# A change to a kernel

A Trainium2 kernel in raw Bass. Each change is traced through the code before it is run; then its result is given, and at the end why.

## The inputs

The reference program's inputs, by name, type and shape:

~~~text
L0_attn_x: float32 [16, 512, 256]
L0_attn_c_attn_w: float32 [768, 256]
L0_attn_c_attn_b: float32 [768]
L0_attn_q2l_w: float32 [32, 16]
L0_attn_q2l_b: float32 [32]
L0_attn_kv2l_w: float32 [32, 16]
L0_attn_kv2l_b: float32 [32]
L0_attn_l2o_w: float32 [16, 32]
L0_attn_l2o_b: float32 [16]
L0_attn_wqk_w: float32 [32, 32]
L0_attn_wqk_b: float32 [32]
L0_attn_cproj_w: float32 [256, 256]
L0_attn_cproj_b: float32 [256]
L0_ffn_wg: float32 [64, 256]
L0_ffn_shared_w1: float32 [1536, 256]
L0_ffn_shared_w2: float32 [256, 768]
L0_ffn_expert_w1: float32 [64, 1536, 256]
L0_ffn_expert_w2: float32 [64, 256, 768]
~~~

## The kernel

This version passes the check below. Parts that the changes do not touch are left out, as marked.

~~~python
from contextlib import ExitStack
import numpy as np
import concourse.bass as bass
from concourse import mybir
ALU = mybir.AluOpType
ACT = mybir.ActivationFunctionType
AX = mybir.AxisListType
F32 = mybir.dt.float32
BF16 = mybir.dt.bfloat16
I32 = mybir.dt.int32
P = 128
BATCH, SEQ, C = 16, 512, 256
TOK = BATCH * SEQ
CC = C // P
E, TOPK, CAP, F = 64, 8, 160, 768
FC = F // P
BLK = 512
TPB = BLK // P
NBLK = TOK // BLK
NT = TOK // P
ROW = C + E
GRP = 4
NG = E // GRP
TAIL = CAP - P
NH, HD, L = 16, 16, 32
EPS = 1e-5
FLT_EPS = float(np.finfo(np.float32).eps)
def need(eng, sem, value):
    if isinstance(value, int) and value <= 0:
        return
    eng.wait_ge(sem, value)
# ... lines 32 to 34 left out
    def step(self, instruction):
        instruction.then_inc(self.sem, 1)
        self.n += 1
# ... lines 38 to 49 left out
    for step in (lambda: dve.reciprocal(out[:], std[:]),
                 lambda: dve.tensor_tensor(tmp[:], out[:], out[:], ALU.mult),
                 lambda: dve.tensor_tensor(tmp[:], tmp[:], var[:], ALU.mult),
                 lambda: dve.tensor_scalar(tmp[:], tmp[:], -0.5, 1.5, ALU.mult, ALU.add),
                 lambda: dve.tensor_tensor(out[:], out[:], tmp[:], ALU.mult)):
        st.step(step())
        st.settle()
class Blk:
# ... lines 58 to 60 left out
    def plus(self, k):
        return Blk(self.pair, self.odd + k)
def pairs_loop(nc, eng, n_blocks, body, steps=None):
    body(Blk(0, 0), 2)
    start = steps.n if steps else 0
    body(Blk(0, 1), 2)
    per = 2 * (steps.n - start) if steps else 0
    turns = n_blocks // 2 - 2
    with eng.Fori(1, 1 + turns) as pair:
        if steps:
            steps.loop(pair - 1, per)
        body(Blk(pair, 0), 2)
        body(Blk(pair, 1), 2)
    if steps:
        steps.end_loop(turns)
    body(Blk(n_blocks // 2 - 1, 0), 1)
    body(Blk(n_blocks // 2 - 1, 1), 0)
def token_major(dram, i):
    return dram[bass.ds(i * BLK, BLK), :].rearrange("(t p) n -> p t n", p=P)
def ffn_dense(nc, tag, src, acc, xtab, cumtab, cend_dram, a):
    with ExitStack() as ctx:
        def sb(name, shape, dt=F32):
            return ctx.enter_context(nc.sbuf_tensor(f"{tag}_{name}", shape, dt))
        def sem(name):
            return nc.alloc_semaphore(f"{tag}_{name}")
        ident = sb("ident", [P, P])
        tri_f = sb("tri_f", [P, TPB, BLK])
        tri = sb("tri", [P, TPB, BLK], BF16)
# ... lines 89 to 94 left out
        xT = [sb(f"xT{b}", [P, CC, BLK]) for b in range(2)]
        hT = [sb(f"hT{b}", [P, FC, BLK]) for b in range(2)]
        silu = [sb(f"silu{b}", [P, BLK]) for b in range(2)]
        xout = [sb(f"xout{b}", [P, TPB, C]) for b in range(2)]
        gates_out = [sb(f"gates_out{b}", [P, TPB, E]) for b in range(2)]
        cum_sb = [sb(f"cum{b}", [E, BLK]) for b in range(2)]
# ... lines 101 to 125 left out
        def bank(name):
            return ctx.enter_context(nc.psum_tensor(f"{tag}_{name}", [P, 512], F32))
# ... lines 128 to 159 left out
        with nc.Block() as block:
            @block.sync
            def _(sp):
# ... lines 163 to 186 left out
                def turn(b, more):
                    need(sp, out_ready, 2 * (b.i - 1))
                    sp.dma_start(xres[b.odd][:], token_major(src, b.i)).then_inc(xres_in[b.odd], 16)
                    if more >= 2:
                        load_x(b.plus(2))
                        keep_xln(b.plus(2))
                    if more >= 1:
                        keep_route(b.plus(1))
# ... lines 195 to 202 left out
            def _(pool):
# ... lines 204 to 206 left out
            def _(pe):
# ... lines 208 to 216 left out
                def logits(b):
                    pe.wait_ge(xT_ready, b.i + 1)
                    for t in range(TPB):
                        for c in range(CC):
                            last = pe.matmul(side[0][:, t * E:(t + 1) * E], xT[b.odd][:, c, t * P:(t + 1) * P],
                                             wg_sb[:, c, :], start=(c == 0), stop=(c == CC - 1))
                    last.then_inc(logits_ready, 1)
                def ranks(b):
                    pe.wait_ge(route_ready, b.i + 1)
                    for t in range(TPB):
                        last = pe.matmul(side[1][0:E, t * P:BLK], mask[:, t, :], tri[:, t, t * P:BLK],
                                         start=(t == 0), stop=(t == TPB - 1), skip_group_check=True)
                    last.then_inc(cum_ready, 1)
                def up(b, f):
                    need(pe, h_ready, b.i * FC + f - 1)
                    for half, dst in ((0, up1[f % 2]), (1, up2[f % 2])):
                        for c in range(CC):
                            o = half * F + f * P
                            last = pe.matmul(dst[:], w1[:, c, o:o + P], xT[b.odd][:, c, :],
# ... lines 236 to 254 left out
                def turn(b, more):
                    if more:
                        turn_x(b.plus(1))
                    up(b, 0)
                    if more:
                        logits(b.plus(1))
                    for f in range(1, FC):
                        up(b, f)
                    if more:
                        ranks(b.plus(1))
# ... lines 265 to 267 left out
            def _(act):
# ... lines 269 to 271 left out
                def out_xT(b):
                    act.wait_ge(turned, b.i + 1)
                    act.activation(xT[b.odd][:, 0, :], side[0][:], ACT.Copy)
                    act.activation(xT[b.odd][:, 1, :], side[1][:], ACT.Copy).then_inc(xT_ready, 1)
# ... lines 276 to 286 left out
                def turn(b, more):
                    if more:
                        out_xT(b.plus(1))
                    silus(b, 0)
                    silus(b, 1)
                    if more:
                        exps(b.plus(1))
                    if more >= 2:
                        std_of(b.plus(2))
# ... lines 296 to 299 left out
            def _(dve):
# ... lines 301 to 361 left out
                def cum_out(b):
# ... lines 363 to 367 left out
                    st.step(dve.tensor_copy(carry[:], cum_sb[b.odd][:, BLK - 1:BLK]))
                    dve.tensor_copy(cend[:, bass.ds(b.i * TPB, TPB)],
                                    cum_sb[b.odd][:, P - 1:BLK:P]).then_inc(cum_read, 1)
# ... lines 371 to 392 left out
                def turn(b, more):
                    if more >= 2:
                        ln_stats(b.plus(2))
                    product(b, 0)
                    if more:
                        route_a(b.plus(1))
                    product(b, 1)
                    if more:
                        route_b(b.plus(1))
                    product(b, 2)
                    if more:
                        route_c(b.plus(1))
                    product(b, 3)
                    product(b, 4)
                    if more >= 2:
                        ln_apply(b.plus(2))
                    product(b, 5)
                    if more:
                        cum_out(b.plus(1))
                    out_sum(b)
                pairs_loop(nc, dve, NBLK, turn, st)
def ffn_routed(nc, tag, acc, xtab, cumtab, cend_dram, a):
# ... lines 415 to 417 left out
    with ExitStack() as ctx:
        def sb(name, shape, dt=F32):
            return ctx.enter_context(nc.sbuf_tensor(f"{tag}_{name}", shape, dt))
        def sem(name):
            return nc.alloc_semaphore(f"{tag}_{name}")
        def bank(name):
            return ctx.enter_context(nc.psum_tensor(f"{tag}_{name}", [P, 512], F32))
# ... lines 425 to 446 left out
        xT = sb("xT", [P, CC, GRP, CAP])
# ... lines 448 to 482 left out
        def groups_loop(eng, body, steps=None):
            start = steps.n if steps else 0
            body(0, 2)
            per = steps.n - start if steps else 0
            with eng.Fori(1, NG - 2) as g:
                if steps:
                    steps.loop(g - 1, per)
                body(g, 2)
            if steps:
                steps.end_loop(NG - 3)
            body(NG - 2, 1)
            body(NG - 1, 0)
        with nc.Block() as block:
            @block.sync
            def _(sp):
# ... lines 498 to 512 left out
            def _(pool):
# ... lines 514 to 558 left out
            def _(pe):
# ... lines 560 to 573 left out
                def up(g, k, s):
# ... lines 575 to 580 left out
                    for half, dst in ((0, up1[s]), (1, up2[s])):
                        for j in range(HF):
                            o = half * F + (s * HF + j) * P
                            for c in range(CC):
                                last = pe.matmul(dst[:, j * CAP:(j + 1) * CAP], w1[k][:, c, o:o + P],
                                                 xT[:, c, k, :], start=(c == 0), stop=(c == CC - 1))
# ... lines 587 to 623 left out
            def _(act):
                def out_xT(g):
                    act.wait_ge(turned, 2 * g + 1)
                    for c in range(CC):
                        last = act.activation(xT[:, c, :, 0:P], turn_x[c][:].rearrange("p (k n) -> p k n", k=GRP),
                                              ACT.Copy)
                    last.then_inc(xT_ready, 1)
                def out_xT_tail(g):
                    act.wait_ge(turned, 2 * g + 2)
                    for c in range(CC):
                        last = act.activation(xT[:, c, :, P:CAP],
# ... lines 635 to 664 left out
            def _(dve):
# ... lines 666 to 717 left out
                    x = g * GRP + k
                    dve.wait_ge(silu_ready, 2 * x + s + 1)
                    need(dve, down_ready, x - 1)
                    dve.tensor_tensor(hT[k % 2][:, s * HF:(s + 1) * HF, :],
                                      up1[s][:, 0:HF * CAP].rearrange("p (f n) -> p f n", f=HF),
                                      silu[s][:].rearrange("p (f n) -> p f n", f=HF), ALU.mult).then_inc(h_ready, 1)
                def weigh(g, k):
                    x = g * GRP + k
                    dve.wait_ge(back_ready, x + 1)
                    if k == 0:
                        dve.wait_ge(wy_ready, g + 1)
                    need(dve, y_added, 32 * (x - GRP + 1))
                    st.step(dve.tensor_scalar(y[:, k, :], back[:, 0:C], wy[:, k:k + 1], None, ALU.mult))
                    dve.tensor_scalar(yt[:, k, :], back[0:TAIL, C:2 * C], wyt[:, k:k + 1], None, ALU.mult)\
                       .then_inc(y_ready, 1)
                dve.wait_ge(const_in, 16 * N_CONST)
                tiles_of(0)
                tokens_of(0)
                x_indices(0)
                y_indices(0)
                tiles_of(1)
                tokens_of(1)
                gate_weights(0)
                def turn(g, more):
                    if more >= 1:
                        x_indices(g + 1)
                    product(g, 0, 0)
                    if more >= 2:
                        tiles_of(g + 2)
                    product(g, 0, 1)
                    for k in range(1, GRP):
                        product(g, k, 0)
                        product(g, k, 1)
                        weigh(g, k - 1)
                        if k == 2 and more >= 2:
                            tokens_of(g + 2)
                    weigh(g, GRP - 1)
                    if more >= 1:
                        y_indices(g + 1)
                        gate_weights(g + 1)
                groups_loop(dve, turn, st)
HC = NH // 4
STACK = 3 * L
SHIFT = STACK + 2
# ... lines 762 to 769 stand in the diff
         [("latq", 0), ("latq_s", 0), ("latk", 0), ("latk_s", 0)],
         [("qk", 0), ("latq", 1), ("latq_s", 1), ("max", 12)],
         [("latk", 1), ("latk_s", 1), ("max", 13)],
         [("qk", 1), ("latq", 2), ("latq_s", 2), ("max", 14)],
         [("latk", 2), ("latk_s", 2), ("max", 15)],
         [("qk", 2), ("max", 0), ("max", 1)],
         [("max", 2), ("max", 3)],
         [("max", 4)],
         [("max", 5)],
         [("max", 6), ("max", 7)],
         [("max", 8), ("max", 9)],
         [("max", 10), ("max", 11)],
         [("v", 0), ("v", 1)]]
def read_before(items, n, scalar):
    return sum((name in BY_SCALAR) == scalar for name, _ in items[:n])
def attention(nc, tag, src, dst, a):
    scale = float(np.float32(L ** -0.5))
    FR = mybir.dt.float32r
    with ExitStack() as ctx:
        def sb(name, shape, dt=F32):
            return ctx.enter_context(nc.sbuf_tensor(f"{tag}_{name}", shape, dt))
        def sem(name):
            return nc.alloc_semaphore(f"{tag}_{name}")
        def bank(name):
            return ctx.enter_context(nc.psum_tensor(f"{tag}_{name}", [P, 512], F32))
        ident = sb("ident", [P, P])
        ident_b = sb("ident_b", [P, P], BF16)
        masks_f = sb("masks_f", [P, 2, P])
        masks = sb("masks", [P, 2, P], BF16)
        wqk_in = sb("wqk_in", [P, CC, 2 * C])
        latq_w = sb("latq_w", [P, 2, 2, P])
        latk_w = sb("latk_w", [P, 2, 2, P])
        qk_w = sb("qk_w", [P, P])
        cols = sb("cols", [P, 9])
        cos = sb("cos", [P, BLK])
        sin = sb("sin", [P, BLK])
        kv8 = sb("kv8", [L, P])
        l2o8 = sb("l2o8", [L, P])
        bmask = sb("bmask", [P, P])
        wv = sb("wv", [P, 2, C])
        bv = sb("bv", [P, 2])
        kvb = sb("kvb", [L, 1])
        l2ob = sb("l2ob", [P, C])
        at8 = sb("at8", [P, P])
        wvp = sb("wvp", [P, CC, C])
        bvb = sb("bvb", [P, 2, P])
        kvbb = sb("kvbb", [L, P])
        vbias = sb("vbias", [P, C])
        wp = sb("wp", [P, CC, C])
        pbias = sb("pbias", [P, C])
        xin = sb("xin", [P, TPB, C])
        xres = sb("xres", [P, TPB, C])
        xln = sb("xln", [P, TPB, C])
        xT = sb("xT", [P, CC, BLK])
        qT = sb("qT", [P, CC, BLK])
        kT = sb("kT", [P, CC, BLK])
        rot1 = sb("rot1", [P, BLK])
        rot2 = sb("rot2", [P, BLK])
        rotq = sb("rotq", [P, BLK])
        rotk = sb("rotk", [P, BLK])
        K_HI, K_LO, Q_HI, Q_LO = range(4)
        parts = [sb(f"parts{b}", [P, 4, BLK], FR) for b in range(2)]
        stacks = sb("stacks", [SHIFT, NH - 4, 2, BLK], FR)
        stacks3 = [sb(f"stacks3_{b}", [SHIFT, 4, 2, BLK], FR) for b in range(2)]
        v = sb("v", [P, TPB, NH, L])
        negmax = sb("negmax", [P, TPB, NH])
        m_hi = sb("m_hi", [NH, BLK], FR)
        m_lo = sb("m_lo", [NH, BLK], FR)
        PW = BLK + (BLK - P) + (BLK - 2 * P) + P
        PO = [0, BLK, BLK + BLK - P, PW - P]
        prob = [sb(f"prob{b}", [P, PW]) for b in range(2)]
        o_sb = sb("o", [P, HC, BLK])
        orec = sb("orec", [P, TPB, 4])
        ytok = sb("ytok", [P, TPB, C])
        yT = sb("yT", [P, CC, BLK])
# ... lines 845 to 851 left out
        unused = sb("unused", [P, 1])
        work = [bank(f"work{b}") for b in range(2)]
        smax = [bank(f"smax{b}") for b in range(2)]
        score = [bank(f"score{b}") for b in range(3)]
        obank = bank("obank")
        const_in = sem("const_in")
        set_up = sem("set_up")
        set_mm = sem("set_mm")
        x_in = sem("x_in")
        xres_in = sem("xres_in")
        stack_in = [sem(f"stack_in{c}") for c in range(HC)]
        shift_in = sem("shift_in")
        out_kept = sem("out_kept")
        vec = sem("vec")
        var_ready = sem("var_ready")
        std_ready = sem("std_ready")
        ln_ready = sem("ln_ready")
        front_ready = sem("front_ready")
        front_act = sem("front_act")
        front_dve = sem("front_dve")
        back_ready = sem("back_ready")
        back_act = sem("back_act")
        back_dve = sem("back_dve")
        split_ready = sem("split_ready")
        rotq_ready = sem("rotq_ready")
        smax_ready = sem("smax_ready")
        smax_read = sem("smax_read")
        neg_ready = sem("neg_ready")
        m_ready = sem("m_ready")
        score_ready = sem("score_ready")
        exp_ready = sem("exp_ready")
        pv_ready = sem("pv_ready")
        o_out = sem("o_out")
        xres_ready = sem("xres_ready")
        N_CONST = 17
        items = [x for slot in SLOTS for x in slot if x[0] != "max"]
        front = [x for x in items if x not in BACK]
        assert len(items) % 2 == 0 and [x for x in items if x in BACK] == BACK
        assert items[-2:] == front[-2:] and not any(name in BY_SCALAR for name, _ in items[-2:])
        NFA, NFD = read_before(front, len(front), True), read_before(front, len(front), False)
        NBA, NBD = read_before(BACK, len(BACK), True), read_before(BACK, len(BACK), False)
        def slot_items(k, with_front, with_back):
            return [x for x in SLOTS[k] if x[0] != "max" and (with_back if x in BACK else with_front)]
        def slot_heads(k):
            return [h for name, h in SLOTS[k] if name == "max"]
        def bank_of(item):
            return work[items.index(item) % 2]
        def wait_ready(eng, i, item):
            if item in BACK:
                eng.wait_ge(back_ready, len(BACK) * i + BACK.index(item) + 1)
            else:
                eng.wait_ge(front_ready, len(front) * i + front.index(item) + 1)
        def taken_by(item):
            scalar = item[0] in BY_SCALAR
            if item in BACK:
                return (back_act, NBA, read_before(BACK, BACK.index(item) + 1, True)) if scalar else \
                       (back_dve, NBD, read_before(BACK, BACK.index(item) + 1, False))
            return (front_act, NFA, read_before(front, front.index(item) + 1, True)) if scalar else \
                   (front_dve, NFD, read_before(front, front.index(item) + 1, False))
        def wait_taken(eng, i, item):
            s, per, place = taken_by(item)
            eng.wait_ge(s, per * i + place)
        max_order = [h for slot in SLOTS for name, h in slot if name == "max"]
        MAX_AT = {h: n for n, h in enumerate(max_order)}
        def stacked(b, h):
            return stacks[:, h, :, :] if h < NH - 4 else stacks3[b.odd][:, h - (NH - 4), :, :]
        def turns_of(c):
            at = CHUNKS.index(c)
            return at % 2, CHUNKS[at - 2]
        with nc.Block() as block:
            @block.sync
            def _(sp):
                n = 0
                for dst_, s in ((ident, a["ident"]), (masks_f, a["masks"]), (wqk_in, a["wqkin"]),
                                (latq_w, a["latq"]), (latk_w, a["latk"]), (qk_w, a["qkw"]), (cols, a["cols"]),
                                (cos, a["cos"]), (sin, a["sin"]), (kv8, a["kv8"]), (l2o8, a["l2o8"]),
                                (bmask, a["bmask"]), (wv, a["wv"]), (bv, a["bv"]), (kvb, a["kvb"]),
                                (wp, a["wp"])):
                    sp.dma_start(dst_[:], s).then_inc(const_in, 16)
                    n += 1
                sp.dma_start(l2ob[:], a["l2ob"].unsqueeze(0).to_broadcast([P, C])).then_inc(const_in, 16)
                sp.dma_start(pbias[:], a["pbias"].unsqueeze(0).to_broadcast([P, C])).then_inc(const_in, 16)
                assert n + 2 == N_CONST + 1
                def load_x(i):
                    need(sp, ln_ready, i)
                    sp.dma_start(xin[:], token_major(src, i)).then_inc(x_in, 16)
                def stack(b, c):
                    own, _ = turns_of(c)
                    sp.wait_ge(split_ready, HC * b.i + CHUNKS.index(c) + 1)
                    need(sp, score_ready, 3 * (NH * (b.i - (2 if c == 3 else 1)) + 4 * c + 4))
                    for h in range(4):
                        rows = slice(L * h, L * (h + 1))
                        for r, (k_part, q_part) in enumerate(((K_HI, Q_HI), (K_LO, Q_HI), (K_HI, Q_LO))):
                            sp.dma_start(stacked(b, 4 * c + h)[L * r:L * (r + 1), :, :].bitcast(F32),
                                         parts[own][rows, k_part:q_part + 1:q_part - k_part, :].bitcast(F32))\
                                .then_inc(stack_in[c], 16)
                def shift(b):
                    sp.wait_ge(m_ready, b.i + 1)
                    for r, part in ((STACK, m_hi), (STACK + 1, m_lo)):
                        sp.dma_start(stacks[r:r + 1, :, 1, :].bitcast(F32), part[0:NH - 4, :].bitcast(F32))\
                            .then_inc(shift_in, 16)
                        sp.dma_start(stacks3[b.odd][r:r + 1, :, 1, :].bitcast(F32), part[NH - 4:NH, :].bitcast(F32))\
                            .then_inc(shift_in, 16)
                def keep_out(i):
                    sp.wait_ge(back_dve, NBD * (i + 1))
                    sp.dma_start(token_major(dst, i), xout[:]).then_inc(out_kept, 16)
                load_x(0)
                load_x(1)
                for c in CHUNKS:
                    stack(Blk(0, 0), c)
                shift(Blk(0, 0))
                def turn(b, more):
                    i = b.i
                    if more >= 2:
                        load_x(i + 2)
                    if more:
                        stack(b.plus(1), CHUNKS[0])
                    if not isinstance(i, int) or i > 0:
                        keep_out(i - 1)
                    sp.dma_start(xres[:], token_major(src, i)).then_inc(xres_in, 16)
                    if more:
                        for c in CHUNKS[1:]:
                            stack(b.plus(1), c)
                        shift(b.plus(1))
                pairs_loop(nc, sp, BATCH, turn)
                keep_out(BATCH - 1)
                sp.wait_ge(out_kept, 16 * BATCH)
            @block.tensor
            def _(pe):
                def to_bank(i, item, with_front, with_back):
                    turn_i = i + 1 if item in BACK else i - 1
                    at = items.index(item)
                    before = [x for x in items[at % 2:at:2] if (with_back if x in BACK else with_front)]
                    if before:
                        x = before[-1]
                        wait_taken(pe, turn_i + (-1 if x in BACK else 1), x)
                    else:
                        need(pe, front_dve, NFD * (turn_i + 1))
                    return bank_of(item)
                def front_item(i, item, with_back):
                    name, c = item
                    if name == "xT" and c == 0:
                        pe.wait_ge(ln_ready, i + 1)
                    if (name, c) == ("q", 0):
                        wait_taken(pe, i, ("xT", CC - 1))
                    if (name, c) == ("latq", CHUNKS[0]):
                        wait_taken(pe, i, ("q", CC - 1))
                    if (name, c) == ("latk", CHUNKS[0]):
                        wait_taken(pe, i, ("k", CC - 1))
                    if name == "qk":
                        pe.wait_ge(rotq_ready, HC * i + CHUNKS.index(c) + 1)
                    w = to_bank(i, item, True, with_back)
                    if name == "xT":
                        for t in range(TPB):
                            last = pe.transpose(w[:, t * P:(t + 1) * P], xln[:, t, c * P:(c + 1) * P], ident[:])
                    elif name in ("q", "k"):
                        o = (C if name == "k" else 0) + c * P
                        for h in range(CC):
                            last = pe.matmul(w[:], wqk_in[:, h, o:o + P], xT[:, h, :],
                                             start=(h == 0), stop=(h == CC - 1))
                    elif name == "v":
                        for t in range(2):
                            tok = (2 * c + t) * P
                            for h in range(CC):
                                last = pe.matmul(w[:, t * C:(t + 1) * C], xT[:, h, tok:tok + P], wvp[:, h, :],
                                                 start=(h == 0), stop=(h == CC - 1))
                    elif name == "qk":
                        last = pe.matmul(w[:], qk_w[:], rotq[:], start=True, stop=True)
                    else:
                        lw, x = (latq_w, qT) if "q" in name[3:4] else (latk_w, kT)
                        last = pe.matmul(w[:], lw[:, c % 2, int(name.endswith("_s")), :], x[:, c // 2, :],
                                         start=True, stop=True)
                    last.then_inc(front_ready, 1)
                def max_tile(b, h, t):
                    if h % 4 == 0 and t == 0:
                        pe.wait_ge(stack_in[h // 4], 16 * 12 * (b.i + 1))
                    if h == 4 * CHUNKS[0] and t == 0:
                        need(pe, m_ready, b.i)
                    n = TPB * (NH * b.i + MAX_AT[h]) + t
                    need(pe, smax_read, n - 1)
                    s, st_ = smax[t % 2], stacked(b, h)
                    pe.matmul(s[:, 0:(t + 1) * P], st_[0:STACK, 1, t * P:(t + 1) * P],
                              st_[0:STACK, 0, 0:(t + 1) * P], start=True, stop=False)
                    pe.matmul(s[:, t * P:(t + 1) * P], ident_b[:], masks[:, 0, :], start=False, stop=True)\
                      .then_inc(smax_ready, 1)
                def turn_maxima(i):
                    pe.wait_ge(smax_read, TPB * NH * (i + 1))
# ... lines 1039 to 1058 stand in the diff
                        pe.wait_ge(exp_ready, 3 * x + kt + 1)
                    if kt == 0:
                        if h == 0:
                            wait_taken(pe, i, ("v", 1))
                            need(pe, o_out, HC * i)
                        elif h % 4 == 0:
                            pe.wait_ge(o_out, HC * i + h // 4)
                    q = L * (h % 4)
                    last = pe.matmul(obank[q:q + L, kt * P:BLK], v[:, kt, h, :],
                                     prob[h % 2][:, PO[kt]:PO[kt] + BLK - kt * P],
# ... lines 1069 to 1074 stand in the diff
                        pe.wait_ge(o_out, HC * i + c + 1)
                        for t in range(TPB):
                            last = pe.transpose(w[:, t * P:(t + 1) * P], o_sb[:, c, t * P:(t + 1) * P], ident[:])
                    elif name == "yT":
                        if c == 0:
                            wait_taken(pe, i, ("o", HC - 1))
                        for t in range(TPB):
                            last = pe.transpose(w[:, t * P:(t + 1) * P], ytok[:, t, c * P:(c + 1) * P], ident[:])
                    else:
                        if c == 0:
                            wait_taken(pe, i, ("yT", CC - 1))
                        for t in range(2):
                            tok = (2 * c + t) * P
                            for h in range(CC):
                                last = pe.matmul(w[:, t * C:(t + 1) * C], yT[:, h, tok:tok + P], wp[:, h, :],
                                                 start=(h == 0), stop=(h == CC - 1))
                    last.then_inc(back_ready, 1)
                pe.wait_ge(const_in, 16 * (N_CONST + 1))
                pe.matmul(work[0][:, 0:P], kv8[:], l2o8[:], start=True, stop=True).then_inc(set_mm, 1)
                pe.wait_ge(set_up, 1)
                for h in range(CC):
                    for g in range(2):
                        pe.matmul(work[1][:, h * C + g * P:h * C + (g + 1) * P], wv[:, g, h * P:(h + 1) * P],
                                  at8[:], start=True, stop=True)
                for g in range(2):
                    pe.matmul(score[0][:, g * P:(g + 1) * P], bvb[:, g, :], at8[:], start=True, stop=False)
                    last = pe.matmul(score[0][:, g * P:(g + 1) * P], kvbb[:], l2o8[:], start=False, stop=True)
                last.then_inc(set_mm, 1)
                pe.wait_ge(set_up, 2)
                for k in range(len(SLOTS)):
                    for item in slot_items(k, True, False):
                        front_item(0, item, False)
                    for h in slot_heads(k):
                        for t in range(TPB):
                            max_tile(Blk(0, 0), h, t)
                turn_maxima(0)
# ... lines 1111 to 1138 stand in the diff
                    if n >= 2:
                        wait_taken(pe, BATCH - 1, BACK[n - 2])
                    back_item(BATCH - 1, item, bank_of(item))
            @block.scalar
            def _(act):
                def std_of(i):
                    act.wait_ge(var_ready, i + 1)
                    act.activation(std[:], varp[:], ACT.Sqrt).then_inc(std_ready, 1)
                def take(i, item):
                    name, c = item
                    if name not in BY_SCALAR:
                        return
                    wait_ready(act, i, item)
                    w = bank_of(item)
                    if name == "xT":
                        act.activation(xT[:, c, :], w[:], ACT.Copy).then_inc(front_act, 1)
                    elif name == "q":
                        act.activation(qT[:, c, :], w[:], ACT.Identity, bias=cols[:, c:c + 1]).then_inc(front_act, 1)
                    elif name == "k":
                        act.activation(kT[:, c, :], w[:], ACT.Identity, bias=cols[:, 2 + c:3 + c])\
                           .then_inc(front_act, 1)
                    else:
                        act.activation(yT[:, c, :], w[:], ACT.Copy).then_inc(back_act, 1)
                def exps(i, h):
                    x = NH * i + h
                    need(act, pv_ready, x - 1)
                    for j, width in ((0, BLK), (1, BLK - P), (2, BLK - P)):
                        act.wait_ge(score_ready, 3 * x + j + 1)
                        act.activation(prob[h % 2][:, PO[j]:PO[j] + width], score[j][:, 0:width], ACT.Exp,
                                       scale=scale).then_inc(exp_ready, 1)
                def o_take(i, c):
                    act.wait_ge(pv_ready, NH * i + 4 * c + 4)
                    if c == 0:
                        need(act, back_ready, len(BACK) * (i - 1) + HC)
                    act.activation(o_sb[:, c, :], obank[:], ACT.Copy).then_inc(o_out, 1)
                act.wait_ge(const_in, 16 * (N_CONST + 1))
                std_of(0)
                std_of(1)
                for item in front:
                    take(0, item)
                def turn(b, more):
                    i = b.i
                    def banked(k):
                        for item in slot_items(k, more > 0, not isinstance(i, int) or i > 0):
                            take(i - 1 if item in BACK else i + 1, item)
                    banked(0)
                    for h in range(NH):
                        exps(i, h)
                        banked(h + 1)
# ... lines 1188 to 1192 left out
                    banked(NH + 1)
                pairs_loop(nc, act, BATCH, turn)
                for item in BACK:
                    take(BATCH - 1, item)
            @block.gpsimd
            def _(pool):
# ... lines 1199 to 1203 left out
                pairs_loop(nc, pool, BATCH, turn)
            @block.vector
            def _(dve):
# ... lines 1207 to 1227 left out
                def take(i, item):
# ... lines 1229 to 1233 left out
                    if name == "v":
                        if c == 0:
                            need(dve, pv_ready, NH * i)
                        for t in range(2):
                            last = dve.tensor_tensor(v[:, 2 * c + t, :, 0:HD],
                                                     w[:, t * C:(t + 1) * C].rearrange("p (h d) -> p h d", h=NH),
                                                     vbias[:].rearrange("p (h d) -> p h d", h=NH), ALU.add)
# ... lines 1241 to 1243 left out
                    elif name == "o":
# ... lines 1245 to 1251 left out
                    elif name == "proj":
# ... lines 1253 to 1257 left out
                    elif name == "qk":
                        bias = cols[:, 8:9]
                        own, before = turns_of(c)
                        p_ = parts[own]
                        need(dve, stack_in[before], 16 * 12 * (i + (CHUNKS.index(c) >= 2)))
# ... lines 1263 to 1269 left out
                    else:
# ... lines 1271 to 1275 left out
                        else:
# ... lines 1277 to 1279 left out
                            if is_q:
                                dve.tensor_tensor(rotq[:], rot1[:], rot2[:], ALU.add).then_inc(rotq_ready, 1)
                                dve.wait_ge(rotq_ready, HC * i + CHUNKS.index(c) + 1)
                            else:
                                need(dve, split_ready, HC * i + CHUNKS.index(c))
                                st.step(dve.tensor_tensor(rotk[:], rot1[:], rot2[:], ALU.add))
                            st.settle()
                def maxima(i, h):
                    for t in range(TPB):
                        n = TPB * (NH * i + MAX_AT[h]) + t
# ... lines 1290 to 1294 left out
                def split_maxima(i):
                    dve.wait_ge(neg_ready, i + 1)
                    need(dve, shift_in, 64 * i)
                    st.step(dve.tensor_copy(m_hi[:], smax[0][0:NH, :]))
                    st.settle()
                    dve.tensor_tensor(m_lo[:], smax[0][0:NH, :], m_hi[:].bitcast(F32), ALU.subtract)\
                       .then_inc(m_ready, 1)
                dve.wait_ge(const_in, 16 * (N_CONST + 1))
                st.step(dve.tensor_copy(ident_b[:], ident[:]))
                st.step(dve.tensor_copy(masks[:], masks_f[:]))
# ... lines 1305 to 1320 left out
                dve.tensor_tensor(vbias[:], score[0][:, 0:C], l2ob[:], ALU.add).then_inc(set_up, 1)
# ... lines 1322 to 1325 left out
                for k in range(len(SLOTS)):
                    for item in slot_items(k, True, False):
                        take(0, item)
                    for h in slot_heads(k):
# ... lines 1330 to 1332 left out
                def turn(b, more):
                    i = b.i
                    for k in range(len(SLOTS)):
                        if k == len(SLOTS) - 1 and more:
                            split_maxima(i + 1)
                        for item in slot_items(k, more > 0, not isinstance(i, int) or i > 0):
                            take(i - 1 if item in BACK else i + 1, item)
                        if more:
                            for h in slot_heads(k):
# ... lines 1342 to 1346 left out
                pairs_loop(nc, dve, BATCH, turn, st)
                for item in BACK:
                    take(BATCH - 1, item)
def program(nc, a):
    def scratch(name, shape):
        return nc.dram_tensor(name, shape, F32, kind="Internal").ap()
# ... lines 1353 to 1359 left out
    attention(nc, "at", x1, x2, a)
    ffn_dense(nc, "d2", x2, a["out"], xtab, cumtab, cend, a)
    ffn_routed(nc, "r2", a["out"], xtab, cumtab, cend, a)
def laid_out(v):
    f = {k: np.asarray(x) for k, x in v.items()}
# ... lines 1365 to 1375 left out
    tri = np.zeros((P, TPB, BLK), np.float32)
    for t in range(TPB):
        tri[:, t, :] = np.arange(BLK)[None, :] >= t * P + part[:, None]
    m["tri"] = tri
    m["slot"] = np.stack([part] * GRP + [P + part % TAIL, part], 1).astype(np.float32)
    first = GRP * np.arange(NG)
    m["erow"] = np.stack([np.broadcast_to(first + k, (P, NG)) for k in range(GRP)]
                         + [first[None] + part[:, None] // TAIL], 2).astype(np.float32)
# ... lines 1384 to 1411 left out
    m["l2ob"] = np.tile(f["L0_attn_l2o_b"], NH)
# ... lines 1413 to 1415 left out
    m["masks"] = np.stack([hidden, hidden.T], 1).astype(np.float32)
    return {k: np.ascontiguousarray(x) for k, x in m.items()}
def kernel(**inputs):
# ... lines 1419 to 1422 left out
    args = {k: nc.dram_tensor(f"in_{k}", x.shape, F32, kind="ExternalInput").ap() for k, x in arrays.items()}
    args["out"] = nc.dram_tensor("out_0", (TOK + P, C), F32, kind="ExternalOutput").ap()
    program(nc, args)
    r = run_bass_kernel_spmd(nc, [{f"in_{k}": x for k, x in arrays.items()}], core_ids=[0])
    return r.results[0]["out_0"][0:TOK].reshape(BATCH, SEQ, C)
~~~

## The check

Each version is built for the chip and then run in the instruction-level simulator with its race detector on. The run must end, and the outputs must be finite and agree with the reference within bounds. A version can fail by a data race, a semaphore race, a deadlock, NaN or inf, wrong values, a read of memory that it has not written, or a refusal by the build. The simulator fills memory that was never written with NaN and refuses most reads of bytes that still belong to an earlier tile.

## Change 1, to the kernel above

~~~diff
--- before.py
+++ after.py
@@ -762,8 +762,8 @@
 CHUNKS = (3, 0, 1, 2)
 BACK = [("o", c) for c in range(HC)] + [("yT", c) for c in range(CC)] + [("proj", u) for u in range(2)]
 BY_SCALAR = ("xT", "q", "k", "yT")
-SLOTS = [[("o", 0), ("o", 1), ("xT", 0), ("xT", 1)],
-         [("q", 0), ("q", 1), ("o", 2), ("o", 3)],
+SLOTS = [[("o", 0), ("xT", 0), ("o", 1), ("xT", 1)],
+         [("o", 2), ("q", 0), ("o", 3), ("q", 1)],
          [("k", 0), ("k", 1), ("latq", 3), ("latq_s", 3)],
          [("latk", 3), ("latk_s", 3), ("yT", 0), ("yT", 1)],
          [("qk", 3), ("proj", 0), ("proj", 1)],
@@ -1039,20 +1039,19 @@
                     for t in range(TPB):
                         last = pe.transpose(smax[0][0:NH, t * P:(t + 1) * P], negmax[:, t, :], ident[:])
                     last.then_inc(neg_ready, 1)
-                def scores(b, h):
+                def scores(b, h, kt):
                     x = NH * b.i + h
-                    if h == 0:
+                    if h == 0 and kt == 0:
                         pe.wait_ge(shift_in, 64 * (b.i + 1))
                     st_ = stacked(b, h)
-                    for kt in range(TPB):
-                        s, o = (score[kt], 0) if kt < 3 else (score[2], BLK - 2 * P)
-                        if kt < 3:
-                            need(pe, exp_ready, 3 * (x - 1) + kt + 1)
-                        pe.matmul(s[:, o:o + BLK - kt * P], st_[:, 0, kt * P:(kt + 1) * P], st_[:, 1, kt * P:BLK],
-                                  start=True, stop=False)
-                        last = pe.matmul(s[:, o:o + P], ident_b[:], masks[:, 1, :], start=False, stop=True)
-                        if kt != 2:
-                            last.then_inc(score_ready, 1)
+                    s, o = (score[kt], 0) if kt < 3 else (score[2], BLK - 2 * P)
+                    if kt < 3:
+                        need(pe, exp_ready, 3 * (x - 1) + kt + 1)
+                    pe.matmul(s[:, o:o + BLK - kt * P], st_[:, 0, kt * P:(kt + 1) * P], st_[:, 1, kt * P:BLK],
+                              start=True, stop=False)
+                    last = pe.matmul(s[:, o:o + P], ident_b[:], masks[:, 1, :], start=False, stop=True)
+                    if kt != 2:
+                        last.then_inc(score_ready, 1)
                 def weighted(i, h, kt):
                     x = NH * i + h
                     if kt < 3:
@@ -1069,6 +1068,11 @@
                                      start=(kt == 0), stop=(kt == TPB - 1))
                     if kt == TPB - 1:
                         last.then_inc(pv_ready, 1)
+                def merged(own, taken):
+                    for _, (step, args) in sorted([((n + 1.0) / len(own), x) for n, x in enumerate(own)] +
+                                                  [((n + 0.9) / len(taken), x) for n, x in enumerate(taken)],
+                                                  key=lambda x: x[0]):
+                        step(*args)
                 def back_item(i, item, w):
                     name, c = item
                     if name == "o":
@@ -1111,28 +1115,26 @@
                 def turn(b, more):
                     i = b.i
                     with_front, with_back = more > 0, not isinstance(i, int) or i > 0
-                    def banked(k):
-                        for item in slot_items(k, with_front, with_back):
-                            if item in BACK:
-                                back_item(i - 1, item, to_bank(i - 1, item, with_front, with_back))
-                            else:
-                                front_item(i + 1, item, with_back)
-                    banked(0)
+                    def banked(item):
+                        if item in BACK:
+                            back_item(i - 1, item, to_bank(i - 1, item, with_front, with_back))
+                        else:
+                            front_item(i + 1, item, with_back)
+                    for item in slot_items(0, with_front, with_back):
+                        banked(item)
                     for h in range(NH):
-                        scores(b, h)
-                        banked(h + 1)
-                        tiles = [(m, t) for m in slot_heads(h + 1) for t in range(TPB)] if more else []
-                        per = len(tiles) // TPB
-                        for kt in range(TPB):
-                            for m, t in tiles[kt * per:(kt + 1) * per]:
-                                max_tile(b.plus(1), m, t)
-                            if h:
-                                weighted(i, h - 1, kt)
+                        taken = [(banked, (item,)) for item in slot_items(h + 1, with_front, with_back)]
+                        taken += [(max_tile, (b.plus(1), m, t)) for m in slot_heads(h + 1) if more
+                                  for t in range(TPB)]
+                        first = TPB if len(taken) == 2 * TPB else 0
+                        merged([(scores, (b, h, kt)) for kt in range(TPB)], taken[:first])
+                        merged([(weighted, (i, h - 1, kt)) for kt in range(TPB) if h], taken[first:])
                     if more:
                         turn_maxima(i + 1)
                     for kt in range(TPB):
                         weighted(i, NH - 1, kt)
-                    banked(NH + 1)
+                    for item in slot_items(NH + 1, with_front, with_back):
+                        banked(item)
                 pairs_loop(nc, pe, BATCH, turn)
                 wait_taken(pe, BATCH - 2, BACK[-1])
                 for n, item in enumerate(BACK):
~~~

### Trace

1. Hunks in order.
   - `SLOTS` rows 0 and 1: the order of `o`, `xT` and `q` items changes. This feeds `items`, `bank_of` (the parity of the index picks `work[0]` or `work[1]`), `to_bank`, and the order on PE, ACT and DVE.
   - `scores` takes `kt` and issues one key tile per call. It touches `score[0..2]`, `shift_in`, `exp_ready`, `score_ready`.
   - New `merged`: a build-time sort that interleaves two lists of calls.
   - `turn` on PE: `banked` takes one item, and items and max tiles are merged with `scores` or `weighted`.
   - The PE tail `for n, item in enumerate(BACK)` is unchanged context, but calls `bank_of`.

2. New indices in `items`: o0=0, xT0=1, o1=2, xT1=3, o2=4, q0=5, o3=6, q1=7, k0=8, k1=9, latq3=10, latq_s3=11, latk3=12, latk_s3=13, yT0=14, yT1=15, qk3=16, proj0=17, proj1=18. Before the change: o0=0, o1=1, xT0=2, xT1=3, q0=4, q1=5, o2=6, o3=7, with the rest equal. The banks of the four `o` items were 0,1,0,1 and are now 0,0,0,0. `xT` and `q` are now all in bank 1. The asserts still hold: the order of BACK within `items` is o0..o3, yT0, yT1, proj0, proj1, the count is unchanged, and `items[-2:]` is still the two `v` items.

3. Does `to_bank` follow the new parity in the steady turns? `before = [x for x in items[at % 2:at:2] ...]` is computed from `items`, so it does.
   - o1 (at 2) finds o0 and waits for it through `wait_taken(pe, turn_i - 1, o0)`, which is `back_dve`. o2 waits for o1 and o3 for o2.
   - xT0 (at 1) finds nothing and takes `need(pe, front_dve, NFD * (turn_i + 1))`, which covers both `v` items of the previous turn.
   - q0 waits for xT1, q1 for q0, k0 for o3, and k1 for q1.

   A middle turn is guarded.

4. The filtered cases.
   - Prologue and turn 0, `with_back` False: k0 in bank 0 has an empty `before`. In the prologue the guard value is 0 and the bank was used only by set-up, behind `pe.wait_ge(set_up, 2)`; in turn 0 it is `NFD * 1`.
   - Turn 15, `with_front` False: o0 waits `front_dve` at NFD*16, o1..o3 chain, yT0 waits for o3, yT1 has an empty `before` and waits NFD*16, proj0 waits for yT1, proj1 for yT0.

   Inside `turn` every reuse of a work bank is covered.

5. Does `scores` split by `kt` lose a wait? `shift_in` is awaited at h==0, kt==0, ahead of the later tiles on the same queue. kt=2 waits `exp_ready` at 3(x-1)+3; kt=3 writes `score[2]` at column 256 without a wait, after kt=2. `score_ready` rises at kt 0, 1 and 3, so the third count still means both tiles of `score[2]`. A max tile placed between them writes `smax` only. Nothing is lost.

6. `merged`: does an empty list divide by zero? The divisions sit inside the comprehensions, so an empty list gives no term. Keys stay ascending within each list, so items still precede max tiles of their slot. With 8 max tiles and no item, `first` is 4: one head goes with `scores`, the other with `weighted`. A slot with 3 items and one head has 7 entries, so `first` is 0.

7. Can the interleaving deadlock? In iteration h, PE issues `scores(h)` and then items among `weighted(h-1)`. ACT runs `exps(i, h)`, which needs `pv_ready` at x-1, that is heads through h-2, finished an iteration earlier. ACT's items are xT, q, k, yT in slots 0 to 3, taken after `exps(h)`, whose scores precede the items on PE. DVE takes items and then maxima by slot, the order in which PE issues them. The place of `o_take` in ACT's turn is in left-out lines (1188 to 1192); no cycle shows in the printed ones.

8. Now the tail, which does not use `to_bank`:
   `if n >= 2: wait_taken(pe, BATCH - 1, BACK[n - 2])`
   `back_item(BATCH - 1, item, bank_of(item))`.
   It waits for the item two places earlier, which fits banks that alternate over BACK. Is that still so? By step 2 the `o` items are in banks 0,0,0,0. Trip by trip:
   - n=0, o0: the line before the loop waits until proj1 of batch 14 was taken; it writes `work[0]`.
   - n=1, o1: no `wait_taken`; it writes `work[0]` too.
   - n=2, o2: waits until o0 is taken; writes `work[0]`, where o1 may be unread.
   - n=3, o3: waits until o1 is taken; writes `work[0]`, where o2 may be unread.

9. Does another wait hold o1 back? `back_item` has only `pe.wait_ge(o_out, HC * i + c + 1)`: 61 for o0, 62 for o1. `weighted` at h=12 already waited for `o_out` at 63 in the last turn, so both pass at once, or as soon as the fourth copy for o0's predecessors is done. `o_out` is raised by ACT after it copies `obank` into `o_sb`; it says nothing of DVE's read of `work[0]`. The o items are not in `BY_SCALAR`, so DVE reads them, after `back_ready` reaches 8*15+1 for o0. That count is raised by o0's last transpose, and the four transposes of o1 follow directly on the PE queue into all 512 columns of `work[0]`. Nothing orders them after DVE's read.

10. The same bytes are thus written by TensorE while VectorE reads, in one bank. The Trainium skill's PSUM page says that two engines on one bank and quadrant at once raise a collision, that the hardware does not arbitrate, and that the colliding reader gets wrong data. The later tail items: yT0 waits for o3 through its own c == 0 line; yT1 is in bank 1; proj0 waits for yT1 being taken; proj1 follows yT0's read. Only the `o` items are exposed.

11. Weighing: the main loop, the prologue and the new interleaving hold, so the run should get to the tail of batch 15. There the missing order between DVE's read of o0 and PE's write of o1 exists on every schedule. Wrong values for the last batch could follow, but the race detector should meet the unordered access first. Forecast: a data race on `work[0]`.

Verdict before the run: it fails with a data race (chance of passing: 4 in 100).

### Result

The version failed with a data race.

~~~text
PsumBankConflict: PSUM bank conflict (core 0): DVE READ(at_work0) and the earlier PE WRITE(at_work0) both use PSUM bank 0, partitions 0-31, and nothing orders them: the earlier instruction is PE instruction #10193 and engine DVE is only synchronized with PE instructions through #10189.
Prior Instruction I-8868 :  PE Matmult out=[dt.float32@at_work0_set+384:[[512, 128], [1, 128]]] in=[dt.float32@at_ident_set:[[128, 128], [1, 128]], dt.float32@at_o_set+896:[[2048, 128], [1, 128]]] start_tensor_calc=True stop_tensor_calc=True is_transpose=True tile_size=(128, 128) tile_position=(0, 0)  update:S[at_back_ready]++1
Current Instruction I-12589 : DVE Reciprocal wait:S[at_back_dve]>=90 out=[dt.float32@at_orec_set:[[16, 128], [1, 16]]] in=[dt.float32@at_work0_set+16:[[512, 128], [32, 16]]]  update:S[at_vec]++1
~~~

## Trying a fix

Steps 8 and 9 found it. PE #10193 is the last transpose of `o1` (`at_o_set+896`, `c` = 1, `t` = 3); DVE, reading `at_work0` for `o0` at `at_back_dve` 90 = 6 * 15, is synchronized only through #10189. Each tail item must wait for its predecessor.

~~~diff
--- before.py
+++ after.py
@@ -1139,6 +1139,6 @@
                 wait_taken(pe, BATCH - 2, BACK[-1])
                 for n, item in enumerate(BACK):
-                    if n >= 2:
-                        wait_taken(pe, BATCH - 1, BACK[n - 2])
+                    if n >= 1:
+                        wait_taken(pe, BATCH - 1, BACK[n - 1])
                     back_item(BATCH - 1, item, bank_of(item))
             @block.scalar
~~~

Waiting for `BACK[n - 1]` makes the tail serial, so `o1`, `o2` and `o3` each follow the read of their predecessor in `work[0]`, whatever the parity. `yT1` to `proj1` stay covered because all earlier items were awaited in turn. DVE and ACT take tail items in the same order and need nothing later from PE, so no cycle appears. The remaining risk is a fault hidden in left-out lines; the main loop already ran. Chance of passing: 93 in 100.

The patched version passed the check.

The run confirms that the tail waits remove the conflict on `work[0]`; the patched version was not run on a chip. The patch cures the fault but over-orders: "Each tail item must wait for its predecessor" is false for `yT1` and `proj1`, whose predecessors use the other bank. With the patch their writes no longer overlap the reads of `yT0` and `proj0`; waiting for the previous item in the same bank, as `to_bank` does, would keep it.

## Why change 1 failed

A work bank may be rewritten only after its previous item was taken. `wait_taken(pe, BATCH - 1, BACK[n - 2])` met it while the old rows gave the `o` items indices 0, 1, 6 and 7, hence banks 0, 1, 0, 1. The new rows put all four in bank 0, where the item two places earlier is no longer the last one to use the bank. The Trainium skill's PSUM page says the hardware does not arbitrate such a pair and colliding reads mostly return wrong data, so a run on a chip can end with the collision error and wrong values (not run).

The trace in hindsight. The forecast was right. Steps 8 and 9 decided it: o1 in the tail has only the `o_out` wait. Step 9's "62 for o1" is right (4*15+1+1).

False: step 9, "or as soon as the fourth copy for o0's predecessors is done". The wait at h=12 is right (`HC * i + h // 4` is 60+3 = 63), so the counts 61 for o0 and 62 for o1 are already met and both waits pass at once.

False: step 7, "taken after `exps(h)`", for the `xT` items of slot 0: ACT takes them in `banked(0)`, before its first `exps`, and PE issues them before its first `scores`, so no deadlock follows. Step 7 also leaned on left-out ACT lines; the message comes from the tail, behind every interleaved turn on the PE queue, so this run did not deadlock in them, and the patched version ran to the end. DVE's `o` read, left out, is confirmed by the message.

To carry over. When a table that assigns banks by index parity is reordered, recompute the bank of each item and check every wait written for the old alternation, including the drain after the loop that does not go through the common helper.
